# A change to a kernel

A Trainium2 kernel in raw Bass. Each change is traced through the code before it is run; then its result is given, and at the end why.

## The inputs

From the reference program:

~~~python
kernel_name = 'mk_recurrent_d2_jaxref_r8_7e1c09'
~~~

The reference program's inputs, by name, type and shape:

~~~text
L0_attn_x: float32 [8, 512, 128]
L0_attn_wq: float32 [128, 128]
L0_attn_wk: float32 [128, 128]
L0_attn_wv: float32 [128, 128]
L0_attn_wo: float32 [128, 128]
L0_ffn_positions: int32 [128]
L0_ffn_theta: float32 [32]
L0_ffn_gamma1: float32 [128]
L0_ffn_gamma2: float32 [128]
L0_ffn_q_w: float32 [128, 1024]
L0_ffn_q_b: float32 [1024]
L0_ffn_k_w: float32 [128, 1024]
L0_ffn_k_b: float32 [1024]
L0_ffn_v_w: float32 [128, 1024]
L0_ffn_v_b: float32 [1024]
L0_ffn_o_w: float32 [1024, 128]
L0_ffn_o_b: float32 [128]
L0_ffn_router_w: float32 [128, 31]
L0_ffn_router_b: float32 [31]
L0_ffn_sh_w1: float32 [128, 128]
L0_ffn_sh_b1: float32 [128]
L0_ffn_sh_w2: float32 [128, 128]
L0_ffn_sh_b2: float32 [128]
L0_ffn_re_w1: float32 [31, 128, 128]
L0_ffn_re_b1: float32 [31, 128]
L0_ffn_re_w2: float32 [31, 128, 128]
L0_ffn_re_b2: float32 [31, 128]
L1_attn_q_w: float32 [128, 128]
L1_attn_k_w: float32 [128, 128]
L1_attn_v_w: float32 [128, 128]
L1_attn_b_w: float32 [4, 128]
L1_attn_q_cw: float32 [128, 4]
L1_attn_k_cw: float32 [128, 4]
L1_attn_v_cw: float32 [128, 4]
L1_attn_fir_short_w: float32 [4, 32, 5]
L1_attn_fir_long_w: float32 [4, 32, 64]
L1_attn_mlp1_w: float32 [128, 144]
L1_attn_mlp1_b: float32 [128]
L1_attn_mlp2_w: float32 [4, 128]
L1_attn_mlp2_b: float32 [4]
L1_attn_logit_temp: float32 [1]
L1_attn_conv_res_logit: float32 [4]
L1_attn_norm_w: float32 [32]
L1_attn_o_w: float32 [128, 128]
L1_ffn_gate_W: float32 [8, 128]
L1_ffn_W_gate: float32 [8, 512, 128]
L1_ffn_W_up: float32 [8, 512, 128]
L1_ffn_W_down: float32 [8, 128, 512]
~~~

## The kernel

This version passes the check below. Parts that the changes do not touch are left out, as marked.

~~~python
from contextlib import ExitStack
import concourse.bass as bass
from concourse import mybir
import numpy as np
F32 = mybir.dt.float32
BF16 = mybir.dt.bfloat16
ALU = mybir.AluOpType
ACT = mybir.ActivationFunctionType
AX = mybir.AxisListType
P = 128
B, S = 8, 512
NB = S // P
NT = B * NB
NEG = -1.0e30
LN_EPS = 1e-5
H0, D0 = 16, 8
GROUPS_Q = (0, 0, 1, 1, 0, 2)
GROUPS_K = (0, 1, 0, 1, 2, 0)
R0 = len(GROUPS_Q) * D0
H1, D1 = 16, 64
NPAIR = H1 // 2
WCOLS = 2 * P + 4
NE, TOPK = 31, 3
HL, CH, KC, KF, KL = 4, 32, 4, 5, 64
NE2, DF, TOPK2, SINKHORN, SK_EPS = 8, 512, 2, 20, 0.05
WIDTHS = [P * (i + 1) for i in range(NB)]
class Chain:
    def __init__(self, eng, sem):
        self.eng, self.sem, self.n = eng, sem, 0
    def restart(self):
        self.eng.sem_clear(self.sem)
        self.n = 0
    def __call__(self, ins):
        self.n += 1
        ins.then_inc(self.sem, 1)
        self.eng.wait_ge(self.sem, self.n)
class Signals:
    def __init__(self, nc, ctx, prefix):
        self.nc, self.prefix, self.handles = nc, prefix, []
        ctx.callback(self.close)
    def __call__(self, name):
        self.handles.append(self.nc.alloc_semaphore(self.prefix + name))
        return self.handles[-1]
    def close(self):
        self.nc.clear_and_free_semaphores(self.handles)
        self.nc.all_engine_barrier()
def after(eng, sem, count):
    if not isinstance(count, int) or count > 0:
        eng.wait_ge(sem, count)
def bc(ap, n, axis=1):
    u = ap.unsqueeze(axis)
    shape = list(u.shape)
    shape[axis] = n
    return u.to_broadcast(shape)
def prepare(nc, d, st):
    with ExitStack() as ctx:
        sb = lambda name, shape, dt=F32: ctx.enter_context(nc.sbuf_tensor("p_" + name, shape, dt))
# ... lines 58 to 63 left out
        stats = sb("stats", [P, NB, 6])
        mv = sb("mv", [P, NB, 2])
        var = sb("var", [P, NB])
        sd = sb("sd", [P, NB])
        rstd = sb("rstd", [P, NB])
        ssq = sb("ssq", [P, NB])
        ms = sb("ms", [P, NB])
        rms = sb("rms", [P, NB])
        rrms = sb("rrms", [P, NB])
        xnT = sb("xnT", [P, 512])
        xfT = sb("xfT", [P, 512])
        w0 = sb("w0", [P, 6 * P])
        gamma = sb("gamma", [P, P])
        ob = sb("ob", [P, P])
        c0 = sb("c0", [P, S])
        s0 = sb("s0", [P, S])
        t1 = [sb(f"t1{i}", [P, S]) for i in range(2)]
        t2 = [sb(f"t2{i}", [P, S]) for i in range(2)]
        rot = [sb(f"rot{i}", [P, S]) for i in range(2)]
        rest = [sb(f"rest{i}", [P, S]) for i in range(2)]
        parts = [sb(f"parts{i}", [P, 3, S], BF16) for i in range(2)]
        theta = sb("theta", [P, 1])
        sign = sb("sign", [P, 1])
        pos = sb("pos", [P, S])
        ang = sb("ang", [P, S])
        turns = sb("turns", [P, S])
        red = sb("red", [P, S])
        over = sb("over", [P, S])
        xfT_stored = sem("xfT_stored")
        consts_in, x_in = sem("consts_in"), [sem("x_in0"), sem("x_in1")]
        var_ready, sd_ready, xn_ready, ssq_ready = sem("var_ready"), sem("sd_ready"), sem("xn_ready"), sem("ssq_ready")
        ms_ready, rms_ready, xf_ready, acc_ready = sem("ms_ready"), sem("rms_ready"), sem("xf_ready"), sem("acc_ready")
        xnT_done, xfT_done, xnT_ready, xfT_ready = sem("xnT_done"), sem("xfT_done"), sem("xnT_ready"), sem("xfT_ready")
        qk_done, v_done, v_ready = sem("qk_done"), sem("v_done"), sem("v_ready")
        prod_ready, rot_ready, high_ready, rest_ready = sem("prod_ready"), sem("rot_ready"), sem("high_ready"), sem("rest_ready")
        mid_ready, low_ready, stores = sem("mid_ready"), sem("low_ready"), sem("stores")
        red_ready, sin_ready, dve, masks_ready = sem("red_ready"), sem("sin_ready"), sem("dve_steps"), sem("masks_ready")
        block = ctx.enter_context(nc.Block())
        n_consts = 12
        @block.sync
        def _(sp):
            for dst, src in ((w0[:, :], d["w0"]), (c0[:, :], d["cos0"]), (s0[:, :], d["sin0"]),
                             (st["ident"][:, :], d["ident"]), (st["maskf"][:, 0, :], d["mask_q"]),
                             (st["maskf"][:, 1, :], d["mask_k"]), (theta[:, :], d["theta"]),
                             (sign[:, :], d["sign"]), (st["self"][:, :, :], d["sel"]),
                             (gamma[:, :], d["gamma1"].partition_broadcast(P)),
                             (ob[:, :], d["o_b"].partition_broadcast(P)),
                             (pos[:, :], d["pos"].partition_broadcast(P))):
                sp.dma_start(dst, src).then_inc(consts_in, 16)
            def load(b, s):
                sp.dma_start(xs[s][:, :, :], d["x"][b, :, :].rearrange("(t p) d -> p t d", p=P)).then_inc(x_in[s], 16)
            def store(b):
                sp.wait_ge(xfT_ready, b + 1)
                sp.dma_start(d["xfT"][b, :, :], xfT[:, :]).then_inc(xfT_stored, 16)
                for i in range(2):
                    sp.wait_ge(low_ready, 2 * b + i + 1)
                    sp.dma_start(d["parts"][i, b, :, :, :].rearrange("t p s -> p t s"),
                                 parts[i][:, :, :]).then_inc(stores, 16)
            load(0, 0)
            load(1, 1)
            with sp.Fori(0, B // 2 - 1) as i:
                for s in range(2):
                    b = i * 2 + s
                    sp.wait_ge(xn_ready, b + 1)
                    load(b + 2, s)
                    store(b)
            store(B - 2)
            store(B - 1)
            sp.wait_ge(stores, 32 * B)
            sp.wait_ge(xfT_stored, 16 * B)
        @block.vector
        def _(v):
            step = Chain(v, dve)
            v.wait_ge(consts_in, 16 * n_consts)
            for dst, src in ((st["identb"][:, :], st["ident"][:, :]), (st["maskb"][:, :, :], st["maskf"][:, :, :]),
                             (st["selb"][:, :, :], st["self"][:, :, :])):
                last = nc.vector.tensor_copy(dst, src)
            last.then_inc(masks_ready, 1)
            step(nc.vector.memset(st["v0"][:, :, :, :], 1.0))
            step(nc.vector.tensor_scalar(ang[:, :], pos[:, :], theta[:, 0:1], None, ALU.mult))
            step(nc.vector.tensor_scalar(turns[:, :], ang[:, :], float(1 / (2 * np.pi)), None, ALU.mult))
            step(nc.vector.tensor_scalar(turns[:, :], turns[:, :], 12582912.0, None, ALU.add))
            step(nc.vector.tensor_scalar(turns[:, :], turns[:, :], 12582912.0, None, ALU.subtract))
            c1 = 6.28125
            c2 = float(np.float32(np.round((2 * np.pi - c1) * 2**21) / 2**21))
            c3 = float(2 * np.pi - c1 - c2)
            cur = ang
            for c in (c1, c2, c3):
                step(nc.vector.scalar_tensor_tensor(out=red[:, :], in0=turns[:, :], scalar=-c, in1=cur[:, :],
                                                    op0=ALU.mult, op1=ALU.add))
                cur = red
            pi = float(np.nextafter(np.float32(np.pi), np.float32(0)))
            step(nc.vector.tensor_scalar(ang[:, :], red[:, :], pi, -pi, ALU.min, ALU.max))
            step(nc.vector.tensor_scalar(red[:, :], red[:, :], float(np.pi / 2), None, ALU.add))
            step(nc.vector.tensor_scalar(over[:, :], red[:, :], float(np.pi), float(2 * np.pi), ALU.is_gt, ALU.mult))
            step(nc.vector.tensor_tensor(red[:, :], red[:, :], over[:, :], ALU.subtract))
            nc.vector.tensor_scalar(red[:, :], red[:, :], pi, -pi, ALU.min, ALU.max).then_inc(red_ready, 1)
            v.wait_ge(sin_ready, 1)
            step(nc.vector.tensor_scalar(st["sin1"][:, :], st["sin1"][:, :], sign[:, 0:1], None, ALU.mult))
            def norm(b, s):
                step.restart()
                v.wait_ge(x_in[s], 16 * (b // 2) + 16)
                for t in range(NB):
                    last = nc.vector.bn_stats(stats[:, t, :], xs[s][:, t, :])
# ... lines 168 to 258 left out
        def _(pe):
            pe.wait_ge(consts_in, 16 * n_consts)
            with pe.Fori(0, B) as b:
                pe.wait_ge(xn_ready, b + 1)
                pe.wait_ge(xnT_ready, b)
                for t in range(NB):
                    last = nc.tensor.transpose(ps[0][:, t * P:(t + 1) * P], xn[:, t, :], st["ident"][:, :])
# ... lines 266 to 280 left out
                for t in range(NB):
                    last = nc.tensor.transpose(ps[1][:, t * P:(t + 1) * P], xf[:, t, :], st["ident"][:, :])
# ... lines 283 to 295 left out
def e_cols(j, i):
    at = E_AT[j] + (i - j) * P
    return slice(at, at + P)
def attn0(nc, d, st):
    n_heads = B * H0
    per = 8
    n_quads, rounds = n_heads // 4, n_heads // per
    scale = float(1.0 / np.sqrt(np.float32(D0)))
    with ExitStack() as ctx:
        sb = lambda name, shape, dt=F32: ctx.enter_context(nc.sbuf_tensor("a0_" + name, shape, dt))
# ... lines 306 to 312 left out
        rows = [sb(f"rows{i}", [2, 512], BF16) for i in range(2)]
# ... lines 314 to 330 left out
        def _(sp):
            def load(b, slot):
                for dst, i, groups in ((qs, 0, GROUPS_Q), (ks, 1, GROUPS_K)):
                    for r, part in enumerate(groups):
                        sp.dma_start(dst[r * D0:(r + 1) * D0, slot, :, :],
                                     d["parts"][i, b, part, :, :].rearrange("(h e) s -> e h s", e=D0))\
# ... lines 337 to 346 left out
        def _(gp):
# ... lines 348 to 352 left out
            def copy_v(q, s):
                after(gp, oT_done, q - 1)
                b, h = q // 4, (q % 4) * 4
                nc.gpsimd.tensor_copy(vq[s][:, :, :, 0:D0 + 1], st["v0"][:, bass.ds(b * NB, NB), bass.ds(h, 4), :])\
                    .then_inc(vq_ready, 1)
            for q in range(2):
                copy_v(q, q)
            with gp.Fori(1, n_quads // 2) as i:
                for s in range(2):
                    copy_v(2 * i + s, s)
        @block.tensor
        def _(pe):
            def scores(n, r):
                b, h = n // H0, n % H0
                for part, blocks in enumerate(((3,), (2, 0), (1,))):
                    after(pe, e_part, 3 * (n - 2) + (part + 1))
                    for i in blocks:
# ... lines 370 to 372 left out
                        last = nc.tensor.matmul(out[:, i * P:(i + 1) * P], st["identb"][:, :], st["maskb"][:, 0, :],
                                                start=False, stop=True)
                    last.then_inc(s_part, 1)
            def shift_rows(n, r):
                pe.wait_ge(shift_ready, n + 1)
                for i in range(NB):
                    last = nc.tensor.transpose(rg.shift_rows(r)[:, i * P:(i + 1) * P], shift2[r][:, i, :],
                                               st["identb"][:, :])
                last.then_inc(rowsT_done, 1)
            def transposed(n, r):
                b, h = n // H0, n % H0
                pe.wait_ge(rows_ready, n + 1)
                for blocks in ((0,), (1, 3), (2,)):
                    for j in blocks:
# ... lines 387 to 389 left out
                        nc.tensor.matmul(out[:, 0:P], st["identb"][:, :], st["maskb"][:, 1, :], start=False, stop=False)
                        last = nc.tensor.matmul(out, st["selb"][0:2, 0, :], rows[r][:, j * P:S], start=False, stop=True)
                    last.then_inc(sT_part, 1)
            def values(q, s):
# ... lines 394 to 396 left out
                for j in range(NB):
                    for k in range(4):
                        last = nc.tensor.matmul(oT_ps[32 * k:32 * k + 32, j * P:S], vq[s][:, j, k, :],
                                                e[4 * s + k][:, E_AT[j]:E_AT[j] + S - j * P],
                                                start=(j == 0), stop=(j == NB - 1), skip_group_check=True)
                last.then_inc(oT_done, 1)
            def by_token(q, s):
                pe.wait_ge(oT_ready, q + 1)
                after(pe, o_ready, q)
                for t in range(NB):
                    last = nc.tensor.transpose(o_ps[:, t * P:(t + 1) * P], oT[s][:, t * P:(t + 1) * P], st["ident"][:, :])
# ... lines 408 to 429 left out
        def _(v):
            def maxima(n, r):
                after(v, rowsT_done, n - 1)
                for part, blocks in enumerate(((3,), (2, 0), (1,))):
                    v.wait_ge(s_part, 3 * n + (part + 1))
# ... lines 435 to 462 left out
        def _(a):
            def copy_rows(n, r):
                a.wait_ge(rowsT_done, n + 1)
                after(a, sT_part, 3 * (n - 1))
                nc.scalar.copy(rows[r][:, :], rg.shift_rows(r)).then_inc(rows_ready, 1)
            def exps(n, r, k):
                at = 0
                for part, piece in enumerate(rg.whole(r)):
                    a.wait_ge(sT_part, 3 * n + (part + 1))
                    nc.scalar.activation(e[k][:, at:at + piece.shape[1]], piece, ACT.Exp, scale=scale).then_inc(e_part, 1)
                    at += piece.shape[1]
            def copy_values(q, s):
                a.wait_ge(oT_done, q + 1)
                after(a, o_done, q - 1)
                nc.scalar.copy(oT[s][:, :], oT_ps[:, :]).then_inc(oT_ready, 1)
            def round_(i, first, last):
                for k in range(per):
                    n, r, q, s = i * per + k, k % 2, 2 * i + k // 4, k // 4
                    copy_rows(n, r)
                    if k % 4 == 0:
                        after(a, oT_done, q - 1)
                    exps(n, r, k)
                    if k % 4 == 2 and not (first and s == 0):
                        copy_values(q - 1, 1 - s)
            heads(a, round_)
            copy_values(n_quads - 1, 1)
def state(nc, ctx):
    sb = lambda name, shape, dt=F32: ctx.enter_context(nc.sbuf_tensor(name, shape, dt))
    return {
        "ident": sb("ident", [P, P]), "identb": sb("identb", [P, P], BF16),
        "maskf": sb("maskf", [P, 2, P]), "maskb": sb("maskb", [P, 2, P], BF16),
        "self": sb("self", [4, 2, P]), "selb": sb("selb", [4, 2, P], BF16),
        "sin1": sb("sin1", [P, S]), "cos1": sb("cos1", [P, S]),
    }
def attn1(nc, d, st):
    n_pairs = NPAIR * B
    steps = 3 * n_pairs
    BLOCKS = (((3, 0),), ((2, 0), (0, 3 * P)), ((1, 0),))
    with ExitStack() as ctx:
        sb = lambda name, shape, dt=F32: ctx.enter_context(nc.sbuf_tensor("a1_" + name, shape, dt))
        ps = lambda name, shape: ctx.enter_context(nc.psum_tensor("a1_" + name, shape, F32))
        sem = Signals(nc, ctx, "a1_")
        two = lambda name, shape, dt=F32: [sb(f"{name}{i}", shape, dt) for i in range(2)]
        s_ps = [ps(f"s_ps{i}", [P, 2, 512]) for i in range(2)]
        pt_ps = ps("pt_ps", [P, 2, 512])
        X, Y = ps("x_ps", [P, 512]), ps("y_ps", [P, 512])
        w = sb("w", [P, NPAIR, WCOLS])
        wv = sb("wv", [P, NPAIR * P])
        wo = sb("wo", [P, NPAIR, P + 1])
        xT = two("xT", [P, S])
        tables = [[sb("cosq", [P, S]), sb("sinq", [P, S])], [st["cos1"], st["sin1"]]]
        qT, kT = two("qT", [P, S]), two("kT", [P, S])
        sw, t1, t2 = two("sw", [P, S]), two("t1", [P, S]), two("t2", [P, S])
        v_ = two("v", [P, NB, 4 * P])
        p = [sb(f"p{i}", [P, 2, 512]) for i in range(4)]
        nmax, den, rden = ([sb(f"{name}{i}", [P, 4]) for i in range(4)] for name in ("nmax", "den", "rden"))
        e = two("e", [P, 2, NB, S])
        cx = sb("cx", [P, NPAIR, S])
        oT = sb("oT", [P, S])
        w_in = [sem(f"w_in{i}") for i in range(NPAIR)]
# ... lines 523 to 530 left out
        halves = [slice(h * D1, (h + 1) * D1) for h in range(2)]
        def width(i):
            return (i + 1) * P
# ... lines 534 to 548 left out
        def _(pe):
            def project(n, c):
                b, k = n // NPAIR, n % NPAIR
                if c == 0:
                    pe.wait_ge(w_in[k], 16)
                    pe.wait_ge(xT_in[b % 2], 16 * (b // 2) + 16)
                    if n == 1:
                        pe.wait_ge(v_ready, NB)
                    elif n == 2:
                        pe.wait_ge(qk_read, 4)
                    elif n > 2:
                        pe.wait_ge(v_ready, min(NB + n - 2, 2 * B * NB))
                        pe.wait_ge(qk_read, 2 * n)
                else:
                    pe.wait_ge(qk_read, 2 * n + 1)
                nc.tensor.matmul(X[:, :], w[:, k, c * P:(c + 1) * P], xT[b % 2][:, :], start=True, stop=True)\
                    .then_inc(qk_done, 1)
            def project_v(i):
                group, t = i // NB, i % NB
                b, half = group // 2, group % 2
                if i == 0:
                    pe.wait_ge(wv_in, 16)
                    pe.wait_ge(qk_read, 2)
                elif i < NB:
                    pe.wait_ge(v_ready, i)
                else:
                    pe.wait_ge(xT_in[b % 2], 16 * (b // 2) + 16)
                    pe.wait_ge(qk_read, 2 * (i - NB + 3))
                nc.tensor.matmul(X[:, :], xT[b % 2][:, t * P:(t + 1) * P], wv[:, half * 512:(half + 1) * 512],
                                 start=True, stop=True).then_inc(vp_done, 1)
            def scores(g):
                n, out = g // 3, s_ps[g % 2]
                s = n % 2
                pe.wait_ge(rot_ready, 2 * n + 2)
                after(pe, exp_done, g - 1)
                for at, (i, c) in enumerate(BLOCKS[g % 3]):
                    for h, hh in enumerate(halves):
# ... lines 586 to 594 stand in the diff
                after(pe, e_ready, g)
                for i, c in BLOCKS[g % 3]:
                    for h in range(2):
                        for j in range(i + 1):
                            at = slice(c + j * P, c + (j + 1) * P)
                            last = nc.tensor.transpose(pt_ps[:, h, at], p[g % 4][:, h, at], st["ident"][:, :])
                last.then_inc(pT_done, 1)
            def values(n):
                k, s = n % NPAIR, (n // 4) % 2
                pe.wait_ge(e_ready, 3 * n + 3)
                pe.wait_ge(v_ready, NB * (n // 4) + NB)
                after(pe, cx_ready, n)
                if k == 0:
                    after(pe, acc_ready, n // NPAIR)
                for j in range(NB):
                    for h, hh in enumerate(halves):
                        at = (n % 4) * P + h * D1
                        last = nc.tensor.matmul(Y[hh, j * P:S], v_[s][:, j, at:at + D1], e[n % 2][:, h, j, j * P:S],
                                                start=(j == 0), stop=(j == NB - 1), skip_group_check=True)
                last.then_inc(ctx_done, 1)
            def output(b):
                pe.wait_ge(wo_in, 16)
                pe.wait_ge(cx_ready, NPAIR * (b + 1))
                for k in range(NPAIR):
                    last = nc.tensor.matmul(Y[:, :], wo[:, k, 0:P], cx[:, k, :], start=(k == 0), stop=(k == NPAIR - 1))
                last.then_inc(o_done, 1)
            def by_token(b):
                pe.wait_ge(oT_ready, b + 1)
                for t in range(NB):
                    last = nc.tensor.transpose(Y[:, t * P:(t + 1) * P], oT[:, t * P:(t + 1) * P], st["ident"][:, :])
                last.then_inc(y_done, 1)
            project(0, 0)
            project(0, 1)
            for i in range(NB):
                project_v(i)
            project(1, 0)
            scores(0)
            project(1, 1)
            scores(1)
            for g in range(steps + 4):
                n, k = g // 3, g % 3
# ... lines 636 to 653 stand in the diff
                    transposes(g - 1)
        @block.vector
        def _(v):
            for i, table in enumerate(("cos1", "sin1")):
                last = nc.vector.tensor_scalar(tables[0][i][:, :], st[table][:, :], float(1.0 / np.sqrt(D1)), None, ALU.mult)
            last.then_inc(tables_ready, 1)
            v.wait_ge(tables_ready, 1)
            def rotate(n, c):
                k = n % NPAIR
                v.wait_ge(qk_done, 2 * n + c + 1)
                after(v, rot_ready, 2 * n + c - 1)
                nc.vector.stream_shuffle(sw[c][:, :], X[:, :], [i ^ 1 for i in range(32)]).then_inc(sw_ready, 1)
                nc.vector.scalar_tensor_tensor(out=t1[c][:, :], in0=X[:, :], scalar=w[:, k, 2 * P + 2 * c:2 * P + 2 * c + 1],
                                               in1=tables[c][0][:, :], op0=ALU.add, op1=ALU.mult).then_inc(qk_read, 1)
                v.wait_ge(sw_ready, 2 * n + c + 1)
                nc.vector.scalar_tensor_tensor(out=t2[c][:, :], in0=sw[c][:, :],
                                               scalar=w[:, k, 2 * P + 2 * c + 1:2 * P + 2 * c + 2],
                                               in1=tables[c][1][:, :], op0=ALU.add, op1=ALU.mult).then_inc(prod_ready, 1)
            def maxima(g):
                v.wait_ge(s_done, g + 1)
                for at, (i, c) in enumerate(BLOCKS[g % 3]):
                    last = nc.vector.tensor_reduce(nmax[g % 4][:, 2 * at:2 * at + 2], s_ps[g % 2][:, :, c:c + width(i)],
                                                   AX.X, ALU.max, negate=True)
                last.then_inc(max_ready, 1)
            def reciprocals(g):
                v.wait_ge(exp_done, g + 1)
                cols = 2 * len(BLOCKS[g % 3])
                nc.vector.reciprocal(rden[g % 4][:, 0:cols], den[g % 4][:, 0:cols]).then_inc(rden_ready, 1)
            def biased(n):
                k = n % NPAIR
                v.wait_ge(ctx_done, n + 1)
                v.wait_ge(wo_in, 16)
                after(v, o_done, n // NPAIR)
                nc.vector.tensor_scalar(cx[:, k, :], Y[:, :], wo[:, k, P:P + 1], None, ALU.add).then_inc(cx_ready, 1)
            def add(b):
                v.wait_ge(y_done, b + 1)
                at = st["acc"][:, b * NB:(b + 1) * NB, :]
                nc.vector.tensor_tensor(at, at, Y[:, :].rearrange("p (t d) -> p t d", d=P), ALU.add).then_inc(acc_ready, 1)
            rotate(0, 0)
            rotate(0, 1)
            rotate(1, 0)
            maxima(0)
            rotate(1, 1)
            maxima(1)
            for g in range(steps + 4):
                n, k = g // 3, g % 3
                if g < steps:
                    reciprocals(g)
# ... lines 702 to 715 stand in the diff
        def _(gp):
            def rotated(n, c):
                gp.wait_ge(prod_ready, 2 * n + c + 1)
                after(gp, s_done, 3 * (n - 1))
                dst = (qT, kT)[c][n % 2]
                nc.gpsimd.tensor_tensor(dst[:, :], t1[c][:, :], t2[c][:, :], ALU.add).then_inc(rot_ready, 1)
            def scale(g):
                gp.wait_ge(rden_ready, g + 1)
                for at, (i, c) in enumerate(BLOCKS[g % 3]):
                    for h in range(2):
                        piece = p[g % 4][:, h, c:c + width(i)]
                        last = nc.gpsimd.tensor_scalar(piece, piece, rden[g % 4][:, 2 * at + h:2 * at + h + 1], 1.0,
                                                       ALU.mult, ALU.mult)
                last.then_inc(p_ready, 1)
            rotated(0, 0)
            rotated(0, 1)
            rotated(1, 0)
            rotated(1, 1)
# ... lines 734 to 742 stand in the diff
            def exps(g):
                a.wait_ge(max_ready, g + 1)
                after(a, pT_done, g - 3)
                after(a, rden_ready, g - 3)
                for at, (i, c) in enumerate(BLOCKS[g % 3]):
                    for h in range(2):
                        col = slice(2 * at + h, 2 * at + h + 1)
                        last = nc.scalar.activation(p[g % 4][:, h, c:c + width(i)], s_ps[g % 2][:, h, c:c + width(i)], ACT.Exp,
                                                    bias=nmax[g % 4][:, col], accum_out=den[g % 4][:, col])
                last.then_inc(exp_done, 1)
            def keep(g):
                n = g // 3
                a.wait_ge(pT_done, g + 1)
                after(a, ctx_done, n - 1)
                for i, c in BLOCKS[g % 3]:
                    last = nc.scalar.copy(e[n % 2][:, :, 0:i + 1, i * P:(i + 1) * P],
                                          pt_ps[:, :, c:c + width(i)].rearrange("p h (j q) -> p h j q", q=P))
                last.then_inc(e_ready, 1)
            def copy_v(i):
                group, t = i // NB, i % NB
                a.wait_ge(vp_done, i + 1)
                after(a, ctx_done, 4 * (group - 1))
                nc.scalar.copy(v_[group % 2][:, t, :], X[:, :]).then_inc(v_ready, 1)
            def copy_o(b):
                a.wait_ge(o_done, b + 1)
                after(a, y_done, b)
                nc.scalar.copy(oT[:, :], Y[:, :]).then_inc(oT_ready, 1)
            for i in range(NB):
                copy_v(i)
            exps(0)
            for g in range(steps + 4):
                n, k = g // 3, g % 3
                if 2 <= g <= steps + 1:
# ... lines 776 to 783 stand in the diff
    G = 2 * NB
    rounds = NT // G
    with ExitStack() as ctx:
        sb = lambda name, shape, dt=F32: ctx.enter_context(nc.sbuf_tensor("r_" + name, shape, dt))
        sem = Signals(nc, ctx, "r_")
        psb = lambda name: ctx.enter_context(nc.psum_tensor("r_" + name, [P, 512], F32))
        anT_ps, gT_ps = [psb("anT_ps0"), psb("anT_ps1")], [psb("gT_ps0"), psb("gT_ps1")]
        lg_ps, g3_ps = psb("lg_ps"), psb("g3_ps")
        bank = lambda banks, t: banks[t // NB][:, t % NB * P:(t % NB + 1) * P]
        sq = sb("sq", [P, G, P])
        ssq, ms, rms, rr = (sb(n, [P, G]) for n in ("ssq", "ms", "rms", "rr"))
        an = sb("an", [P, G, P])
        anT = sb("anT", [P, 2, S])
        gamma = sb("gamma", [P, P])
        wr = sb("wr", [P, NE])
        rb = sb("rb", [P, NE])
        down = sb("down", [P, NE])
        top, den, rden, vmax, kmax = (sb(n, [P, G]) for n in ("top", "den", "rden", "vmax", "kmax"))
        lg, ex, rem, eq, key, hot, gk, gates, rest = (sb(n, [P, G, NE]) for n in
                                                           ("lg", "ex", "rem", "eq", "key", "hot", "gk", "gates", "rest"))
        g3 = sb("g3", [P, G, 3 * NE], BF16)
        g3T = sb("g3T", [3 * NE, 2, S], BF16)
        gT = sb("gT", [NE, 2, S])
        consts_in, stores, dve = sem("consts_in"), sem("stores"), sem("dve_steps")
        ssq_ready, ms_ready, rms_ready, an_ready = sem("ssq_ready"), sem("ms_ready"), sem("rms_ready"), sem("an_ready")
# ... lines 809 to 812 left out
        def _(sp):
            for dst, src in ((gamma[:, :], d["gamma2"].partition_broadcast(P)), (wr[:, :], d["router_w"]),
                             (rb[:, :], d["router_b"].partition_broadcast(P)), (down[:, :], d["down"].partition_broadcast(P))):
                sp.dma_start(dst, src).then_inc(consts_in, 16)
# ... lines 817 to 825 left out
        def _(v):
            step = Chain(v, dve)
            v.wait_ge(consts_in, 64)
# ... lines 829 to 896 left out
        def _(pe):
            pe.wait_ge(consts_in, 64)
            with pe.Fori(0, rounds) as b:
                pe.wait_ge(an_ready, b + 1)
                pe.wait_ge(anT_ready, b)
                for t in range(G):
                    last = nc.tensor.transpose(bank(anT_ps, t), an[:, t, :], st["ident"][:, :])
# ... lines 904 to 912 left out
                for t in range(G):
                    nc.tensor.transpose(g3_ps[0:3 * NE, 64 * t:64 * t + 64].bitcast(BF16), g3[:, t, :], st["identb"][:, :])
                    last = nc.tensor.transpose(bank(gT_ps, t)[0:NE, :], gates[:, t, :], st["ident"][:, :])
                last.then_inc(gT_done, 1)
def experts(nc, d, st):
    n_exp = NE + 1
    per = 2 * n_exp
    SLOTS = 4
    with ExitStack() as ctx:
        sb = lambda name, shape, dt=F32: ctx.enter_context(nc.sbuf_tensor("x_" + name, shape, dt))
        sem = Signals(nc, ctx, "x_")
        psb = lambda name: ctx.enter_context(nc.psum_tensor("x_" + name, [P, 512], F32))
        two = lambda name, shape, dt=F32: [sb(f"{name}{i}", shape, dt) for i in range(2)]
# ... lines 926 to 938 left out
        consts_in, stores = sem("consts_in"), sem("stores")
# ... lines 940 to 968 left out
        def _(sp):
            for dst, src in ((b2[:, :], d["b2"]), (sh_b2[:, :], d["sh_b2"]),
                             (self_[:, :, :], d["sel_e"])):
                sp.dma_start(dst, src).then_inc(consts_in, 16)
# ... lines 973 to 986 left out
        def _(pe):
            pe.wait_ge(consts_in, 48)
# ... lines 989 to 1022 left out
        def _(a):
            a.wait_ge(consts_in, 48)
# ... lines 1025 to 1036 left out
        def _(v):
            v.wait_ge(consts_in, 48)
# ... lines 1039 to 1051 left out
def join0(nc, d, st):
    with ExitStack() as ctx:
        sb = lambda name, shape, dt=F32: ctx.enter_context(nc.sbuf_tensor("j_" + name, shape, dt))
# ... lines 1055 to 1084 left out
        def _(pe):
            pe.wait_ge(w_in, 16)
            with pe.Fori(0, B) as b:
                pe.wait_ge(tile_in, b * 32 + 32)
                pe.wait_ge(f_ready, b)
                for k in range(NB):
                    last = nc.tensor.transpose(y_ps[:, k * P:(k + 1) * P], yT[:, k * P:(k + 1) * P], st["ident"][:, :])
# ... lines 1092 to 1094 left out
                for k in range(NB):
                    last = nc.tensor.transpose(cT_ps[:, k * P:(k + 1) * P], cs[:, k, :], st["ident"][:, :])
# ... lines 1097 to 1105 left out
                for k in range(NB):
                    last = nc.tensor.transpose(hT_ps[:, k * P:(k + 1) * P], hs[:, k, :], st["ident"][:, :])
# ... lines 1108 to 1154 left out
def project1(nc, d, st):
    with ExitStack() as ctx:
        sb = lambda name, shape, dt=F32: ctx.enter_context(nc.sbuf_tensor("q_" + name, shape, dt))
# ... lines 1158 to 1176 left out
        consts_in, stores, dve = sem("consts_in"), sem("stores"), sem("dve_steps")
# ... lines 1178 to 1188 left out
        def _(sp):
            for dst, src in ((w[:, :], d["w3"]), (cw[:, :, :], d["cw"]), (fw[:, :], d["fir_short"]),
                             (mask[:, :], d["mask_m"])):
                sp.dma_start(dst, src).then_inc(consts_in, 16)
            with sp.Fori(0, B) as b:
                sp.wait_ge(norm_ready, b + 1)
                for i, src in enumerate((kn, kb, vb)):
# ... lines 1196 to 1200 left out
                for h in range(HL):
                    for c in range(NB):
                        cc = slice(c * CH, (c + 1) * CH)
# ... lines 1204 to 1217 left out
        def _(pe):
            pe.wait_ge(consts_in, 64)
            with pe.Fori(0, B) as b:
# ... lines 1221 to 1230 left out
                for i, src in enumerate((qT[:, :], kT[:, :], vT[:, lead:lead + S])):
                    pe.wait_ge(silu_ready, b * 3 + (i + 1))
                    for t in range(NB):
                        last = nc.tensor.transpose(ps[4 + i][:, t * P:(t + 1) * P], src[:, t * P:(t + 1) * P],
                                                   st["ident"][:, :])
# ... lines 1236 to 1238 left out
                for t in range(NB):
                    last = nc.tensor.transpose(ps[7][:, t * P:(t + 1) * P], shT[:, t * P:(t + 1) * P], st["ident"][:, :])
# ... lines 1241 to 1243 left out
                for i, src in enumerate((qn, kn, kb)):
                    for t in range(NB):
                        last = nc.tensor.transpose(ps[4 + i][:, t * P:(t + 1) * P], src[:, t, :], st["ident"][:, :])
# ... lines 1247 to 1249 left out
                for h in range(HL):
                    hh = slice(h * CH, (h + 1) * CH)
                    for t in range(NB):
                        tt = slice(t * P, (t + 1) * P)
                        last = nc.tensor.matmul(ps[h][:, tt], nT[2][hh, tt], nT[1][hh, tt], start=True, stop=True)
                last.then_inc(m_done, 1)
        @block.vector
        def _(v):
            step = Chain(v, dve)
            v.wait_ge(consts_in, 64)
# ... lines 1260 to 1308 left out
        def _(a):
            with a.Fori(0, B) as b:
# ... lines 1311 to 1317 left out
                for i, dst in enumerate((qT[:, :], kT[:, :], vT[:, lead:lead + S])):
# ... lines 1319 to 1339 left out
def filter_and_solve(nc, d, st):
    per = 8
    n = P // per
    with ExitStack() as ctx:
        sb = lambda name, shape, dt=F32: ctx.enter_context(nc.sbuf_tensor("l_" + name, shape, dt))
# ... lines 1345 to 1372 left out
        def _(pe):
# ... lines 1374 to 1380 left out
            with pe.Fori(0, n // 2) as i:
                for s in range(2):
                    pe.wait_ge(band_in[s], i * 16 + 16)
                    pe.wait_ge(ready, i * 2)
                    for k in range(per):
                        c = i * (2 * per) + (s * per + k)
                        out = ps[s][:, k * NT:(k + 1) * NT]
                        nc.tensor.matmul(out, band[s][:, k, 0:P], tiles[:, :, 1:NB + 1, c], start=True, stop=False,
                                         skip_group_check=True)
                        last = nc.tensor.matmul(out[0:KL, :], band[s][:, k, P:P + KL], tiles[:, :, 0:NB, c],
                                                start=False, stop=True, skip_group_check=True)
# ... lines 1392 to 1416 left out
def scan(nc, d, st):
    with ExitStack() as ctx:
        sb = lambda name, shape, dt=F32: ctx.enter_context(nc.sbuf_tensor("c_" + name, shape, dt))
# ... lines 1420 to 1426 left out
        at = sb("at", [P, HL, B, P])
# ... lines 1428 to 1431 left out
        consts_in, zero = sem("consts_in"), sem("zero")
# ... lines 1433 to 1439 left out
        def _(sp):
            sp.dma_start(mask[:, :], d["mask_a"]).then_inc(consts_in, 16)
            sp.dma_start(hmask[:, :], d["mask_h"]).then_inc(consts_in, 16)
            sp.wait_ge(zero, 1)
            with sp.Fori(0, NB) as t:
                sp.wait_ge(w_done, t)
                for c in range(NB):
                    cc = slice(c * CH, (c + 1) * CH)
# ... lines 1448 to 1452 left out
                for i, dst in enumerate((qT, kT)):
# ... lines 1454 to 1462 left out
        def _(pe):
            pe.wait_ge(zero, 1)
            def clear(banks):
                for bank in banks:
                    nc.tensor.matmul(bank[:, :], zeros[0:1, 0:P], zeros[0:1, :], start=True, stop=False,
                                     skip_group_check=True)
            clear(DS)
            with pe.Fori(0, NB) as t:
                pe.wait_ge(uw_in, t * (6 * 16) + 6 * 16)
                pe.wait_ge(at_ready, t * HL * 2)
                for b in range(B):
                    for h in range(HL):
                        hh = slice(h * CH, (h + 1) * CH)
                        at_ = (b % half) * P
                        last = nc.tensor.matmul(A[b // half][:, at_ + h * CH:at_ + (h + 1) * CH],
                                                inv[:, b * HL + h, :], vb[:, b, hh], start=True, stop=True)
                last.then_inc(u_done, 1)
                pe.wait_ge(u_ready, t + 1)
                for b in range(B):
                    for h in range(HL):
                        hh = slice(h * CH, (h + 1) * CH)
                        at_ = (b % half) * P
                        last = nc.tensor.matmul(A[b // half][hh, at_:at_ + P], kb[:, b, hh], inv[:, b * HL + h, :],
# ... lines 1486 to 1489 left out
                for k in range(HL * 2):
                    h, s = k // 2, k % 2
                    hh = slice(h * CH, (h + 1) * CH)
                    if k >= 2:
                        pe.wait_ge(at_ready, t * (HL * 2) + (k - 1))
                    for i in range(half):
                        last = nc.tensor.matmul(A[s][:, i * P:(i + 1) * P], kT[hh, s * half + i, :],
                                                qT[hh, s * half + i, :], start=True, stop=True)
# ... lines 1498 to 1500 left out
                for c in range(NB):
                    cc = slice(c * CH, (c + 1) * CH)
# ... lines 1503 to 1507 left out
                    for b in range(B):
                        nc.tensor.matmul(OUT[b // half][cc, (b % half) * P:(b % half + 1) * P],
                                         qT[:, b, cc], state_[:, b, :], start=False, stop=False, skip_group_check=True)
                    pe.wait_ge(ua_ready, t * NB + (c + 1))
                    for b in range(B):
                        last = nc.tensor.matmul(DS[b // half][:, (b % half) * P:(b % half + 1) * P],
                                                kn[cc, b, :], ua[cc, b, :], start=False, stop=False,
                                                skip_group_check=True)
                    last.then_inc(ds_done, 1)
                pe.wait_ge(at_ready, t * (HL * 2) + HL * 2)
                for b in range(B):
                    for h in range(HL):
                        hh = slice(h * CH, (h + 1) * CH)
                        at_ = (b % half) * P
                        last = nc.tensor.matmul(OUT[b // half][:, at_ + h * CH:at_ + (h + 1) * CH], at[:, h, b, :],
                                                ua[:, b, hh], start=False, stop=False, skip_group_check=True)
                last.then_inc(out_done, 1)
        @block.vector
        def _(v):
            v.wait_ge(consts_in, 32)
            v.wait_ge(zero, 1)
            seqs = lambda bank: bank[:, :].rearrange("p (b c) -> p b c", c=P)
            with v.Fori(0, NB) as t:
# ... lines 1531 to 1536 left out
                for c in range(NB):
                    cc = slice(c * CH, (c + 1) * CH)
# ... lines 1539 to 1568 left out
def gate1(nc, d, st):
    G = NB * HL
    with ExitStack() as ctx:
        sb = lambda name, shape, dt=F32: ctx.enter_context(nc.sbuf_tensor("g_" + name, shape, dt))
# ... lines 1573 to 1584 left out
        sums, mean, l2 = (sb(n, [P, 4 * G]) for n in ("sums", "mean", "l2"))
# ... lines 1586 to 1590 left out
        mix, o, on, osq = (sb(n, [P, S]) for n in ("mix", "o", "on", "osq"))
        rt = sb("rt", [P, G])
        oT = sb("oT", [P, S])
        consts_in, zero, dve, act = sem("consts_in"), sem("zero"), sem("dve_steps"), sem("act_steps")
# ... lines 1595 to 1603 left out
        def _(sp):
            for dst, src in ((w1[:, :], d["mlp1"]), (w2[:, :], d["mlp2"]), (wo[:, :], d["wo3"]),
# ... lines 1606 to 1609 left out
                sp.dma_start(dst, src).then_inc(consts_in, 16)
# ... lines 1611 to 1628 left out
        def _(v):
            step = Chain(v, dve)
            v.wait_ge(consts_in, 8 * 16)
# ... lines 1632 to 1740 left out
        def _(pe):
            pe.wait_ge(consts_in, 8 * 16)
            pe.wait_ge(zero, 1)
            def sequence(b, hT):
                pe.wait_ge(stat_ready, b + 1)
                pe.wait_ge(statT_ready, b)
                for t in range(NB):
                    last = nc.tensor.transpose(ps[0][:, t * P:(t + 1) * P], stat[:, t, :, :].rearrange("p h k -> p (h k)"),
                                               st["ident"][:, :])
# ... lines 1750 to 1773 left out
                for t in range(NB):
                    last = nc.tensor.transpose(ps[5][:, t * P:(t + 1) * P], on[:, t * P:(t + 1) * P], st["ident"][:, :])
# ... lines 1776 to 1785 left out
def sinkhorn(nc, d, st):
    FOLD = 5
    with ExitStack() as ctx:
        sb = lambda name, shape, dt=F32: ctx.enter_context(nc.sbuf_tensor("k_" + name, shape, dt))
# ... lines 1790 to 1802 left out
        consts_in, lg_done, zero, dve = sem("consts_in"), sem("lg_done"), sem("zero"), sem("dve_steps")
# ... lines 1804 to 1809 left out
        def _(sp):
            sp.dma_start(w[:, :], d["gate_w"]).then_inc(consts_in, 16)
            sp.dma_start(down[:, :], d["down2"].partition_broadcast(P)).then_inc(consts_in, 16)
        @block.tensor
        def _(pe):
            pe.wait_ge(consts_in, 32)
# ... lines 1816 to 1820 left out
            with pe.Fori(0, SINKHORN) as i:
                pe.wait_ge(cm_ready, i + 1)
                nc.tensor.transpose(t_ps[0:NE2, 0:P], cm[:, :], st["ident"][:, :]).then_inc(cmT_done, 1)
                pe.wait_ge(topb_ready, i + 1)
                nc.tensor.matmul(m_ps[:, 0:NE2], topb[:, :], st["ident"][0:NE2, 0:NE2], start=True, stop=True)\
# ... lines 1826 to 1829 left out
        def _(v):
# ... lines 1831 to 1837 left out
            v.wait_ge(consts_in, 32)
# ... lines 1839 to 1906 left out
def experts1(nc, d, st):
    F = DF // P
    with ExitStack() as ctx:
        sb = lambda name, shape, dt=F32: ctx.enter_context(nc.sbuf_tensor("f_" + name, shape, dt))
        sem = Signals(nc, ctx, "f_")
        bank = lambda n: ctx.enter_context(nc.psum_tensor("f_" + n, [P, 512], F32))
# ... lines 1913 to 1951 left out
        def _(pe):
            def hidden(i, k, b, s, n):
# ... lines 1954 to 1956 left out
                for f in range(F):
# ... lines 1958 to 1961 left out
                    ff = slice(f * P, (f + 1) * P)
# ... lines 1963 to 2028 left out
        sb = lambda name, shape, dt=F32, c=ctx: c.enter_context(nc.sbuf_tensor(name, shape, dt))
        st = state(nc, ctx)
# ... lines 2031 to 2056 left out
def layout(inputs):
# ... lines 2058 to 2069 left out
    a["ident"] = np.eye(P, dtype=np.float32)
    a["flip"] = np.ascontiguousarray(a["ident"][::-1])
    q, k = np.indices((P, P))
    a["mask_q"] = np.where(k > q, np.float32(NEG), np.float32(0))
    a["mask_k"] = np.ascontiguousarray(a["mask_q"].T)
# ... lines 2075 to 2107 left out
    same = (q // CH) == (k // CH)
# ... lines 2109 to 2155 left out
~~~

## The check

Each version is built for the chip and then run in the instruction-level simulator with its race detector on. The run must end, and the outputs must be finite and agree with the reference within bounds. A version can fail by a data race, a semaphore race, a deadlock, NaN or inf, wrong values, a read of memory that it has not written, or a refusal by the build. The simulator fills memory that was never written with NaN and refuses most reads of bytes that still belong to an earlier tile. The race detector takes semaphore waits and drains, with what follows from them, as order. Queue order serves between TensorE's matmuls and transposes, except in the row-tile case below; on another engine it does not order a compute instruction's write after an earlier compute instruction's read, whatever the distance. It also counts as data races, when nothing orders them, two engines on one PSUM bank and 32-partition quadrant, reads included; two matmuls from different row tiles of one tiling mode into one bank and quadrant; and two Pool instructions in which different Q7 cores both read or both write the same 16 partitions, the cores being counted from each operand's start partition. A wait on an engine's compute instruction covers its earlier compute instructions. Most reads of SBUF or PSUM bytes last written under another tensor's name are refused, padding included.

## Change 1, to the kernel above

~~~diff
--- before.py
+++ after.py
@@ -586,9 +586,12 @@
                         nc.tensor.matmul(out[:, h, c:c + width(i)], qT[s][hh, i * P:(i + 1) * P], kT[s][hh, 0:width(i)],
                                          start=(at == 0), stop=False, skip_group_check=True)
                 for i, c in BLOCKS[g % 3]:
-                    for h in range(2):
-                        last = nc.tensor.matmul(out[:, h, c + i * P:c + width(i)], st["identb"][:, :], st["maskb"][:, 0, :],
-                                                start=False, stop=True, skip_group_check=True)
+                    for part in range(2):
+                        for h in range(2):
+                            rows = halves[part ^ h]
+                            last = nc.tensor.matmul(out[:, h, c + i * P:c + width(i)], st["identb"][rows, :],
+                                                    st["maskb"][rows, 0, :], start=False, stop=part == 1,
+                                                    skip_group_check=True)
                 last.then_inc(s_done, 1)
             def transposes(g):
                 pe.wait_ge(p_ready, g + 1)
@@ -636,18 +639,18 @@
                 if g + 2 < steps:
                     scores(g + 2)
                 if k == 0:
-                    if n >= 1 and n + NB - 1 < 2 * B * NB:
-                        project_v(n + NB - 1)
+                    if n + 2 < n_pairs:
+                        project(n + 2, 0)
                     if n >= NPAIR + 1 and n % NPAIR == 1:
                         by_token(n // NPAIR - 1)
                 elif k == 1:
                     if 1 <= n <= n_pairs:
                         values(n - 1)
                     if n + 2 < n_pairs:
-                        project(n + 2, 0)
+                        project(n + 2, 1)
                 else:
-                    if n + 2 < n_pairs:
-                        project(n + 2, 1)
+                    if n + NB < 2 * B * NB:
+                        project_v(n + NB)
                     if n >= NPAIR and n % NPAIR == 0:
                         output(n // NPAIR - 1)
                 if 1 <= g <= steps:
@@ -702,14 +705,13 @@
                 if g + 2 < steps:
                     maxima(g + 2)
                 if k == 0:
+                    if n + 2 < n_pairs:
+                        rotate(n + 2, 0)
                     if n >= NPAIR + 1 and n % NPAIR == 1:
                         add(n // NPAIR - 1)
                 elif k == 1:
                     if 1 <= n <= n_pairs:
                         biased(n - 1)
-                    if n + 2 < n_pairs:
-                        rotate(n + 2, 0)
-                else:
                     if n + 2 < n_pairs:
                         rotate(n + 2, 1)
         @block.gpsimd
@@ -734,9 +736,9 @@
             for g in range(steps):
                 n, k = g // 3, g % 3
                 scale(g)
+                if k == 0 and n + 2 < n_pairs:
+                    rotated(n + 2, 0)
                 if k == 1 and n + 2 < n_pairs:
-                    rotated(n + 2, 0)
-                if k == 2 and n + 2 < n_pairs:
                     rotated(n + 2, 1)
         @block.scalar
         def _(a):
@@ -776,8 +778,8 @@
                     keep(g - 2)
                 if g + 1 < steps:
                     exps(g + 1)
-                if k == 0 and n >= 1 and n + NB - 1 < 2 * B * NB:
-                    copy_v(n + NB - 1)
+                if k == 2 and n + NB < 2 * B * NB:
+                    copy_v(n + NB)
                 if k == 2 and n >= NPAIR and n % NPAIR == 0:
                     copy_o(n // NPAIR - 1)
 def route(nc, d, st):
~~~

### Trace

**Step 1. Hunks in order.**
- Hunk 1, `scores(g)`: the mask matmul per block and head (K=128) becomes two K=64 matmuls over `rows = halves[part ^ h]`. It touches `out = s_ps[g % 2]` (two banks, one per h), `st["identb"]`, `st["maskb"]` and `s_done`.
- Hunk 2, PE loop: `project(n+2, 0)` moves to k=0, `project(n+2, 1)` to k=1, and `project_v` to k=2 with index n+NB. It touches bank X, `qk_done`, `vp_done`.
- Hunk 3, Vector loop: `rotate(n+2, 0)` at k=0, `rotate(n+2, 1)` at k=1.
- Hunk 4, Pool loop: `rotated(n+2, 0)` at k=0, `rotated(n+2, 1)` at k=1.
- Hunk 5, Scalar loop: `copy_v(n+NB)` at k=2.

**Step 2. Operands and arithmetic of hunk 1.** `halves` is slice(0,64) and slice(64,128). `st["identb"][rows, :]` is [64,128] bf16 and `st["maskb"][rows, 0, :]` is [64,128] bf16. Both start at the same partition, 0 or 64, which are legal row starts. The output is [128,128] in one bank. The identity's rows 0..63 give mask rows 0..63 and zero elsewhere; the other half gives the rest. The sum over both parts is the full mask, so the values come out as before if the adds land in order. Names `identb` and `maskb` are written in `prepare`, as before. The new local `rows` shadows nothing used in the printed part of this function.

**Step 3. Which row tile writes which bank.** Take g=0, block (3, 0), `out = s_ps[0]`, banks b0 (h=0) and b1 (h=1).
- Score h=0: `qT[s][hh, ...]` with hh=0:64, row tile 0, into b0, start=True.
- Score h=1: hh=64:128, row tile 64, into b1, start=True.
- part 0, h=0: `halves[0]`, row tile 0, into b0. part 0, h=1: `halves[1]`, row tile 64, into b1.
- part 1, h=0: `halves[1]`, row tile 64, into b0. part 1, h=1: `halves[0]`, row tile 0, into b1.

Each output covers 128 partitions, so all four quadrants of the bank are written each time. Is anything between the row-tile-0 writes of b0 and the row-tile-64 write of b0? The printed loop has no wait, and `last.then_inc(s_done, 1)` comes only at the end. The instruction in between, part 0 h=1, is itself row tile 64 and gives no order with row tile 0.

**Step 4. Does queue order serve here?** The Trainium skill's PSUM page says two TensorE writes from different row tiles of one tiling mode into one bank and quadrant raise a collision, or give silently wrong sums when small, and that software must synchronise them. The check states the same exception to TensorE's queue order. Both sets here are K=64 with 128 output columns, thus one tiling mode. The old code's mask matmul used all 128 rows, a different mode from the 64-row scores, so that pair was outside the rule. The new part 1 is inside it: b0 sees tile 0 and then tile 64 unordered. The offending columns are even the same, c+3P to c+4P, and both writes accumulate. This occurs on the first `scores(0)` and on every later g, on any schedule.

**Step 5. Between rounds.** Could `scores(g)` race against `scores(g-2)` in the same banks? `after(pe, exp_done, g - 1)` means exps(g-2) is finished, which itself followed s_done through max_ready. That reuse is ordered. The conflict is only inside one `scores` call.

**Step 6. X bank order after hunk 2.** The sequence on PE is project(0,0), project(0,1), v0..v3, project(1,0), project(1,1), project(2,0) at g=0, project(2,1) at g=1, v4 at g=2, project(3,0) at g=3.
- project(2,0) waits `qk_read` 4, reached by rotate(1,1) in the prologue.
- project_v(4) waits `qk_read` 2·3=6, reached by rotate(2,1), which Vector issues at g=1.
- project(3,0) waits `v_ready` 5 and `qk_read` 6; copy_v(4) is on Scalar at g=2.
- Middle, n=30: v34 waits qk_read 66, given by rotate(32,1) at k=1. project(33,0) waits v_ready min(35,64)=35, met by v34.
- Late: the last v, i=63, is at n=59; project(62,0) at n=60 needs 64, which is met. project(63,0) also needs min(65,64)=64.

The order of X users is unchanged, only shifted by one g, and its constants fit.

**Step 7. Vector and Pool.** For rotated(n+2,0) at g=3n, the wait is `s_done` 3(n+1), meaning scores(3n+2). PE issues that at g=3n before project(n+2,0); it needs exp_done 3n+1, that is exps(3n), issued by Scalar one iteration earlier. The reuse of qT[n%2] is covered by that s_done. rotate(n+2,0) waits rot_ready 2n+3, from rotated(n+1,0), issued three iterations earlier. rotate(n+2,1) waits 2n+4, from rotated(n+1,1). scale(3n+1) follows rotated(n+2,0) on Pool, and PE's transposes(3n) needs only scale(3n). No cycle appears.

**Step 8. Values and copy_v.** copy_v(8) at n=4, k=2 (g=14) waits ctx_done 4; PE issues values(3) at g=13, which needs e_ready 12, from keep(11) at g=13 on Scalar. That is ahead of the copy. values(4) at n=5 needs v_ready 8; v7 is at n=3. For n=4, k=2 the PE call precedes any `output`, and Scalar's copy_v precedes copy_o likewise. The xT reload waits are in lines 534 to 548, left out, so they are not judged; the relative order of the X readers of xT is as before.

**Step 9. Weighing.** The rescheduling closes under its waits. Hunk 1 does not: in each `scores` call, `rows = halves[part ^ h]` with part=1 sends the opposite 64-row tile into the bank and quadrants that the first tile has just written, with no semaphore between. It is met at the first `scores(0)`, regardless of timing, before any value comparison. The forecast is a data race on PSUM.

Verdict before the run: it fails with a data race (chance of passing: 4 in 100).

### Result

The version failed with a data race.

~~~text
PsumBankConflict: PSUM bank conflict (core 0): PE WRITE(a1_s_ps0) and the earlier PE WRITE(a1_s_ps0) both use PSUM bank 0, partitions 0-31, and nothing orders them: the earlier instruction is PE instruction #3850 and engine PE is only synchronized with PE instructions through #3846. PSUM collision: two Tensor Engine matmuls from different row tiles (stationary operands at SBUF partitions 0 and 64, tiling mode 64x128) write the same PSUM bank quadrant (partitions 0-127 and 0-127) without ordering. The PE array runs different row tiles of one tiling mode concurrently; on trn2 this is NRT error 1004 (PSUM_COLLISION) at 4 or more fp32 columns per matmul and silently wrong sums at 1-2 columns.
Prior Instruction I-3042 :  PE Matmult out=[dt.float32@a1_s_ps0_set+384:[[1024, 128], [1, 128]]] in=[dt.bfloat16@maskb_set:[[256, 64], [1, 128]], dt.bfloat16@identb_set:[[128, 64], [1, 128]]] start_tensor_calc=False stop_tensor_calc=False tile_size=(64, 128) tile_position=(0, 0) 
Current Instruction I-3044 :  PE Matmult out=[dt.float32@a1_s_ps0_set+384:[[1024, 128], [1, 128]]] in=[dt.bfloat16@maskb_set+16384:[[256, 64], [1, 128]], dt.bfloat16@identb_set+8192:[[128, 64], [1, 128]]] start_tensor_calc=False stop_tensor_calc=True tile_size=(64, 128) tile_position=(64, 0) 
~~~

## Trying a fix

Steps 3 and 4 found this fault: I-3042 is part 0, h=0 (tile_position (0, 0)), and I-3044 is part 1, h=0 (tile_position (64, 0)), both into a1_s_ps0+384. In two-block rounds, the second block's part 0 repeats it. One PE wait between the two parts must order them.

~~~diff
--- before.py
+++ after.py
@@ -521,4 +521,5 @@
         oT = sb("oT", [P, S])
         w_in = [sem(f"w_in{i}") for i in range(NPAIR)]
+        mask_half = sem("mask_half")
         wv_in, wo_in, xT_in = sem("wv_in"), sem("wo_in"), [sem("xT_in0"), sem("xT_in1")]
         tables_ready, qk_done, qk_read, sw_ready = sem("tables_ready"), sem("qk_done"), sem("qk_read"), sem("sw_ready")
@@ -586,6 +587,9 @@
                         nc.tensor.matmul(out[:, h, c:c + width(i)], qT[s][hh, i * P:(i + 1) * P], kT[s][hh, 0:width(i)],
                                          start=(at == 0), stop=False, skip_group_check=True)
-                for i, c in BLOCKS[g % 3]:
-                    for part in range(2):
+                for part in range(2):
+                    if part == 1:
+                        last.then_inc(mask_half, 1)
+                        pe.wait_ge(mask_half, g + 1)
+                    for i, c in BLOCKS[g % 3]:
                         for h in range(2):
                             rows = halves[part ^ h]
~~~

With `part` outermost, each bank sees its own row tile through the scores and part 0, then a completed wait, then the opposite tile. `scores` runs once per g in rising order, so `mask_half` reaches g + 1 exactly, and `s_done` stays on the last part 1 matmul. Reuse of the banks is ordered by `exp_done`. The risks are one more semaphore and a fault of the new schedule in left-out reload lines; the printed waits close, so a pass is likely. Chance of passing: 88 in 100.

The patched version passed the check.

The run confirms that one wait between the two parts orders the row tiles; the patched version was not run on a chip. The patch cures the fault, but "must" in the cause is too strong, since keeping each bank to one row tile would also do. It gives up any overlap across the boundary between parts and keeps the pairing of tiles within a part. No other printed place needs mending.

## Why change 1 failed

The rule on the Trainium skill's PSUM page decides it: two row tiles of one tiling mode may not write one PSUM bank and quadrant without synchronisation, and queue order does not supply it. Before the change each mask matmul used all 128 rows, another mode than the 64-row scores, and each bank's scores came from one row tile. A chip would be harmed: the page reports error 1004 at four or more fp32 columns per matmul, and these write 128.

The trace in hindsight. The forecast before the run was right, and steps 3 and 4 decided it.

One step is false in a detail. Step 7 says "PE's transposes(3n) needs only scale(3n)"; besides `p_ready` the code has `after(pe, e_ready, g)`, so it also needs e_ready 3n. `keep(3n-1)` comes on Scalar at g=3n+1, the iteration in which PE issues transposes(3n), and no cycle follows.

Counts that hold when recomputed include qk_read 66 for v34, v_ready 35 for project(33,0) and ctx_done 4 for copy_v(8). The patched version keeps the rescheduling and passes, so the check finds no race or deadlock in the two together; the rescheduling was not run alone. The xT reload was left open for its omitted lines.

To carry over. When a matmul is split into pieces over fewer rows, such as K=128 into two of K=64, list the stationary operand's start partition for every matmul into each PSUM bank and quadrant. Two row tiles of one tiling mode there need a wait or an explicit drain between them, unless each bank is made to see only one row tile, for example by copied operands.
